# A change to a kernel

A Trainium2 kernel in raw Bass. Each change is traced through the code before it is run; then its result is given, and at the end why.

## The inputs

From the reference program:

~~~python
kernel_name = 'mk_seq_postln_d4_jaxref_r8_19e0b3'
~~~

The reference program's inputs, by name, type and shape:

~~~text
L0_attn_x: float32 [16, 256, 128]
L0_attn_Wq: float32 [6, 128, 128]
L0_attn_bq: float32 [6, 128]
L0_attn_Wk: float32 [6, 128, 128]
L0_attn_bk: float32 [6, 128]
L0_attn_Wv: float32 [6, 128, 128]
L0_attn_bv: float32 [6, 128]
L0_attn_Wo: float32 [6, 128, 128]
L0_attn_bo: float32 [6, 128]
L0_attn_W1: float32 [6, 128, 512]
L0_attn_b1: float32 [6, 512]
L0_attn_W2: float32 [6, 512, 128]
L0_attn_b2: float32 [6, 128]
L0_attn_ln1_g: float32 [6, 128]
L0_attn_ln1_b: float32 [6, 128]
L0_attn_ln2_g: float32 [6, 128]
L0_attn_ln2_b: float32 [6, 128]
L0_attn_lnf_g: float32 [128]
L0_attn_lnf_b: float32 [128]
L0_ffn_shared_w1: float32 [512, 128]
L0_ffn_shared_w2: float32 [128, 512]
L0_ffn_experts_w1: float32 [8, 512, 128]
L0_ffn_experts_w2: float32 [8, 128, 512]
L0_ffn_gate_w: float32 [8, 128]
L1_attn_p20_decay_log: float32 [64]
L1_attn_p20_theta: float32 [64]
L1_attn_ctrl_W: float32 [128, 544]
L1_attn_ctrl_b: float32 [544]
L1_attn_p20c_W: float32 [128, 384]
L1_attn_qconv_w: float32 [128, 4]
L1_attn_kconv_w: float32 [128, 4]
L1_attn_vconv_w: float32 [128, 4]
L1_attn_mnorm_scale: float32 [8]
L1_attn_vnorm_scale: float32 [128]
L1_attn_ramp_logit: float32 [128]
L1_attn_out_W: float32 [256, 128]
L1_attn_out_b: float32 [128]
L1_ffn_w_gate: float32 [352, 128]
L1_ffn_w_up: float32 [352, 128]
L1_ffn_w_down: float32 [128, 352]
L2_attn_Wq: float32 [128, 128]
L2_attn_bq: float32 [128]
L2_attn_Wk: float32 [128, 32]
L2_attn_bk: float32 [32]
L2_attn_Wv: float32 [128, 32]
L2_attn_bv: float32 [32]
L2_attn_Wc: float32 [32, 64]
L2_attn_We: float32 [64, 32]
L2_attn_Wo: float32 [128, 128]
L2_attn_bo: float32 [128]
L2_attn_gamma: float32 [128]
L2_attn_beta: float32 [128]
L2_ffn_w1_w: float32 [512, 128]
L2_ffn_w1_s: float32 [512]
L2_ffn_w2_w: float32 [512, 128]
L2_ffn_w2_s: float32 [512]
L2_ffn_h1_w: float32 [512, 512]
L2_ffn_h1_s: float32 [512]
L2_ffn_h2_w: float32 [512, 512]
L2_ffn_h2_s: float32 [512]
L2_ffn_w3_w: float32 [128, 512]
L2_ffn_w3_s: float32 [128]
L3_attn_Wq: float32 [128, 128]
L3_attn_Wk: float32 [128, 128]
L3_attn_Wv: float32 [128, 128]
L3_attn_Wo: float32 [128, 128]
L3_ffn_w_freq_real: float32 [128, 128]
L3_ffn_w_freq_imag: float32 [128, 128]
L3_ffn_bias: float32 [128]
~~~

## The kernel

This version passes the check below. Parts that the changes do not touch are left out, as marked.

~~~python
from contextlib import ExitStack
import numpy as np
import concourse.bass as bass
from concourse import mybir
ALU = mybir.AluOpType
ACT = mybir.ActivationFunctionType
AX_X = mybir.AxisListType.X
F32 = mybir.dt.float32
BF16 = mybir.dt.bfloat16
U32 = mybir.dt.uint32
P = 128
SEQS, S, D = 16, 256, 128
# ... lines 13 to 119 left out
HEADS, HD, HT = 16, 8, 4
# ... lines 121 to 152 left out
        V = self.c.nc.vector
# ... lines 154 to 181 left out
def encoder(c, base):
    nc = c.nc
    with ExitStack() as ctx:
# ... lines 185 to 209 left out
        s_init, s_zero, s_rows_in = sem("init"), sem("zeroed"), sem("bit_rows_loaded")
# ... lines 211 to 302 left out
        def _(pool):
            G = nc.gpsimd
            none = no[:].broadcast_to([P, GROUP])
            nought = no[:].unsqueeze(2).broadcast_to([P, JT, HEADS])
# ... lines 307 to 327 left out
            def hold(layer, half, g):
# ... lines 329 to 336 left out
                G.tensor_tensor(held[:, half, g % 2], c.H[:, grp(g)], bias.broadcast_to([P, GROUP]), ALU.add).then_inc(s_held[half], 1)
# ... lines 338 to 343 left out
            G.memset(v[:], 0.0).then_inc(s_zero, 1)
            pool.wait_ge(s_zero, 1)
# ... lines 346 to 670 left out
        def _(dve):
# ... lines 672 to 679 left out
            def move_v(layer, nxt, g, b):
                dve.wait_ge(s_vp, at(layer, GROUPS, g + 1, nxt))
                s = SEQ_G * g % SLOTS
                for i in range(SEQ_G):
                    bias = LQ["bv"].rearrange("p (h d) -> p h d", d=HD).unsqueeze(1).broadcast_to([P, JT, HEADS, HD])
# ... lines 685 to 696 left out
            def scale_masked(layer, u):
                dve.wait_ge(s_u, at(layer, SEQS, u + 1))
                dve.wait_ge(s_fallen, at(layer, SEQS, u + 1))
                f = fallen[:, u % 2].unsqueeze(2).broadcast_to([P, JT * HEADS, VW])
                V.tensor_tensor(masked[:, u % 2], misc[:, 0:JT * HEADS * VW].rearrange("p (h v) -> p h v", v=VW), f, ALU.mult).then_inc(s_masked, 1)
            def normalise(layer, u, half):
# ... lines 703 to 716 left out
                V.tensor_tensor(out, num[:, half, :, :, 1:VW], rec[:, half].unsqueeze(3).broadcast_to([P, JT, hh, HD]), ALU.mult).then_inc(s_att, 1)
# ... lines 718 to 789 left out
            V.tensor_tensor(h, h, W["pos"].unsqueeze(1).broadcast_to([P, SEQS, S]), ALU.add).then_inc(N2.s_done, GROUPS)
# ... lines 791 to 923 left out
def rope_attention(c, base):
    nc = c.nc
    with ExitStack() as ctx:
# ... lines 927 to 947 left out
        s_init, s_zero, s_rows_in, s_neg = sem("init"), sem("zeroed"), sem("ones_loaded"), sem("mask_ready")
# ... lines 949 to 1014 left out
        def _(pool):
            G = nc.gpsimd
            none = no[:].broadcast_to([P, GROUP])
            nought = no[:].unsqueeze(2).broadcast_to([P, JT, HEADS])
# ... lines 1019 to 1047 left out
            G.memset(v[:], 0.0).then_inc(s_zero, 1)
            pool.wait_ge(s_zero, 1)
# ... lines 1050 to 1072 left out
        def _(pe):
# ... lines 1074 to 1081 left out
            def fill(u, f):
# ... lines 1083 to 1096 left out
                T_.matmul(ps[:, :, kw - P:kw], c.ident_bf[:], neg[:, 0:1].broadcast_to([P, n, P]), start=False, stop=True,
# ... lines 1098 to 1103 left out
            def scores_t(u, T, ch):
# ... lines 1105 to 1112 left out
                for g in range(0, 4, 2 + 2 * ch):
                    n = 2 + 2 * ch
                    last = T_.matmul(p2[ch][:, g:g + n, 0:P], c.ident_bf[:], neg[:, 1:2].broadcast_to([P, n, P]), start=False, stop=True,
# ... lines 1116 to 1232 left out
        def _(dve):
# ... lines 1234 to 1247 left out
            def normalise(u, half):
# ... lines 1249 to 1257 left out
                V.tensor_tensor(out, sums[:, :, :, 1:VW], rec[:, half].unsqueeze(3).broadcast_to([P, JT, hh, HD]), ALU.mult).then_inc(s_att, 1)
# ... lines 1259 to 1360 left out
def experts(c, base):
    nc = c.nc
    with ExitStack() as ctx:
# ... lines 1364 to 1427 left out
        def _(dve):
            W.wait(dve)
            with dve.Fori(0, GROUPS) as i:
# ... lines 1431 to 1437 left out
                mine = logits[:].unsqueeze(3).broadcast_to(full)
                other = logits[:].unsqueeze(2).broadcast_to(full)
                nc.vector.tensor_tensor(above[:], other, mine, ALU.is_gt)
                step(2, nc.vector.tensor_tensor(equal[:], other, mine, ALU.is_equal))
                before = W["before"].rearrange("p (a b) -> p a b", a=EXPERTS).unsqueeze(1).broadcast_to(full)
# ... lines 1443 to 1447 left out
                step(6, nc.vector.tensor_tensor(shifted[:], logits[:], top[:].unsqueeze(2).broadcast_to(three), ALU.subtract))
# ... lines 1449 to 1452 left out
                step(10, nc.vector.tensor_tensor(gates[:], weight[:], total[:].unsqueeze(2).broadcast_to(three), ALU.mult))
# ... lines 1454 to 1484 left out
class Quantiser:
# ... lines 1486 to 1492 left out
    def run(self, dve, n, x, out, done):
# ... lines 1494 to 1497 left out
        bc = lambda a: a.unsqueeze(2).broadcast_to([P, B, BLK])
# ... lines 1499 to 1625 left out
def linear_attention(c, base):
    nc = c.nc
    with ExitStack() as ctx:
# ... lines 1629 to 1670 left out
        def _(pool):
# ... lines 1672 to 1674 left out
            for k in SLOTS_K:
                if 0 <= k < GROUPS:
# ... lines 1677 to 1681 left out
                    q_t = qf[:, k % 2, 3].rearrange("p (j h d) -> p j h d", j=KVH, d=HD).unsqueeze(3).broadcast_to(shape)
                    s_t = last_sums[:].rearrange("p (j v d) -> p j v d", j=KVH, d=HD).unsqueeze(2).broadcast_to(shape)
# ... lines 1684 to 1686 left out
                if 0 <= k + 1 < GROUPS:
# ... lines 1688 to 1693 left out
                    for s in range(2):
                        k_s = kf[:, s * n * HD:(s + 1) * n * HD].rearrange("p (j d) -> p j d", d=HD).unsqueeze(2).broadcast_to([P, n, VW, HD])
                        v_s = v1[:, s * n:(s + 1) * n].unsqueeze(3).broadcast_to([P, n, VW, HD])
# ... lines 1697 to 1788 left out
        def _(dve):
# ... lines 1790 to 1820 left out
            def products(g, t):
# ... lines 1822 to 1827 left out
                q_t = qf[:, g % 2, t].rearrange("p (j h d) -> p j h d", j=KVH, d=HD).unsqueeze(3).broadcast_to(shape)
                s_t = bank[2 + t][:, 0:PAIR].rearrange("p (j v d) -> p j v d", j=KVH, d=HD).unsqueeze(2).broadcast_to(shape)
# ... lines 1830 to 1841 left out
            def divide(g):
# ... lines 1843 to 1851 left out
                V.tensor_tensor(att[:].rearrange("p t (h d) -> p (t h) d", h=HEADS), flat[:, :, 1:VW],
                                rec[:].unsqueeze(2).broadcast_to([P, TILES * HEADS, HD]), ALU.mult).then_inc(s_att, 1)
# ... lines 1854 to 2011 left out
def delta_rule(c, base):
    nc = c.nc
    with ExitStack() as ctx:
# ... lines 2015 to 2017 left out
        q_all, k_all, ka_all, dec_all = (sb(n, [P, SEQS, S]) for n in ("q_all", "k_all", "ka_all", "dec_all"))
# ... lines 2019 to 2022 left out
        delta_inputs(c, base, W, q_all, k_all, ka_all, dec_all, bv_all, pn_all)
        delta_scan(c, W, q_all, k_all, ka_all, dec_all, bv_all)
        delta_output(c, base, W, pn_all, bv_all)
    return base + GROUPS
def delta_inputs(c, base, W, q_all, k_all, ka_all, dec_all, bv_all, pn_all):
    nc = c.nc
    with ExitStack() as ctx:
# ... lines 2030 to 2053 left out
        both = lambda a: a[:].unsqueeze(1).broadcast_to([P, SEQ_G, S])
# ... lines 2055 to 2091 left out
        def _(dve):
# ... lines 2093 to 2123 left out
            with dve.Fori(0, GROUPS) as i:
# ... lines 2125 to 2158 left out
                step(n, V.tensor_copy(dec_all[:, ds(i * SEQ_G, SEQ_G), :], seqs(gates[:, 0])))
# ... lines 2160 to 2173 left out
                n += 1
                step(n, V.tensor_copy(k_all[:, ds(i * SEQ_G, SEQ_G), :], seqs(zin[:])))
                n += 1
                step(n, V.tensor_tensor(ka_all[:, ds(i * SEQ_G, SEQ_G), :], seqs(zin[:]), seqs(gates[:, 1]), ALU.mult))
                assert n == DVE_N, n
                dve.wait_ge(s_moved, i + 1)
                V.memset(tmp[:, 0:1], 0.0).then_inc(s_out, 1)
        @block.scalar
        def _(act):
            W.wait(act)
            SC = nc.scalar
            act.wait_ge(s_tab, 11)
            SC.activation(half_sin[:], sin[:], ACT.Sin).then_inc(s_trig, 1)
            SC.activation(half_cos[:], turns[:], ACT.Sin).then_inc(s_trig, 1)
            SC.activation(w[:, 12:13], W["decay"], ACT.Exp).then_inc(s_dec, 1)
            act.wait_ge(s_dec, 1)
            SC.activation(w[:, 11:12], w[:, 12:13], ACT.Exp, scale=-1.0).then_inc(s_dec, 1)
            SC.activation(ramp[:], W["ramp"], ACT.Sigmoid).then_inc(s_trig, 1)
            act.wait_ge(s_fill, 1)
            with act.Fori(0, GROUPS) as i:
                def do(k, *a, **kw):
                    SC.activation(*a, **kw).then_inc(s_act, 1)
                for j in range(3):
                    act.wait_ge(s_pe, i * PE_N + (2 + j))
                    do(1 + j, padded[:, j, :, 3:S + 3], seqs(bank[2 + j]), ACT.Identity, bias=W["bctrl"][:, j:j + 1])
                act.wait_ge(s_pe, i * PE_N + 5)
                do(4, gates[:, 0], bank[5], ACT.Sigmoid, bias=W["bctrl"][:, 3:4])
                act.wait_ge(s_pe, i * PE_N + 6)
                do(5, gates[:, 1], bank[6], ACT.Sigmoid, bias=W["bctrl"][:, 4:5])
                act.wait_ge(s_dve, i * DVE_N + 7)
                do(6, sq[:], y[:], ACT.Square)
                act.wait_ge(s_pe, i * PE_N + 8)
                do(7, root[:], bank[7], ACT.Sqrt, scale=1.0 / D, bias=W["eps"])
                for j in range(3):
                    act.wait_ge(s_dve, i * DVE_N + (9 + 4 * (j + 1)))
                    do(8 + j, conv[:, j], conv[:, j], ACT.Silu)
                for j in range(2):
                    act.wait_ge(s_dve, i * DVE_N + (22 + j))
                    if j == 1:
                        act.wait_ge(s_pe, i * PE_N + 12)
                    do(11 + 2 * j, sq[:], conv[:, j], ACT.Square)
                    act.wait_ge(s_pe, i * PE_N + (12 + j))
                    if j == 1:
                        act.wait_ge(s_dve, i * DVE_N + 28)
                    do(12 + 2 * j, root[:], bank[7], ACT.Sqrt, bias=W["eps"])
def delta_scan(c, W, q_all, k_all, ka_all, dec_all, bv_all):
    nc = c.nc
    with ExitStack() as ctx:
        own = []
        def sem(n):
            own.append(nc.alloc_semaphore(name="rule_" + n))
            return own[-1]
        def sb(n, shape, dt=F32): return ctx.enter_context(nc.sbuf_tensor("rule_" + n, shape, dt))
        PAIRS, BLOCK, ERRS = S // 2, 8, 4
        BLOCKS = PAIRS // BLOCK
        first = lambda a: a[:, :, 0:S].rearrange("p b (i t) -> p b i t", t=2)[:, :, :, 0]
        second = lambda a: a[:, :, 0:S].rearrange("p b (i t) -> p b i t", t=2)[:, :, :, 1]
        qk = sb("qk", [P, SEQS, PAIRS])
        u = sb("u", [P, SEQS, PAIRS])
        states = sb("states", [P, 2, SEQS, HD])
        against = sb("against", [P, 2, 2, SEQS, HD])
        terms = sb("terms", [P, 3, SEQS, HD])
        asked = sb("asked", [P, 2, BLOCK, 2, SEQS, HD])
        share = sb("share", [P, 2, BLOCK, SEQS, HD])
        wanted = sb("wanted", [P, 2, 2 * BLOCK, SEQS, HD])
        s_zero, s_pre, s_gram, s_ready = sem("zeroed"), sem("prepared"), sem("gram_ready"), sem("vectors_ready")
        s_state, s_against, s_err, s_terms, s_decayed = sem("state_ready"), sem("against_ready"), sem("error_ready"), sem("terms_ready"), sem("decayed")
        s_asked, s_share, s_wanted, s_placed, s_read, s_kept = (sem("asked_ready"), sem("share_ready"), sem("wanted_spread"), sem("wanted_placed"),
                                                               sem("read_ready"), sem("read_kept"))
        bank = c.bank
        errs = [bank[b][:, 0:2 * SEQS * HD].rearrange("p (t b v) -> p t b v", t=2, b=SEQS) for b in range(ERRS)]
        read = [bank[4 + b][:, 0:2 * BLOCK * SEQS].rearrange("p (i t b) -> p i t b", t=2, b=SEQS) for b in range(2)]
        gram = [bank[b].rearrange("p (b i) -> p b i", b=SEQS // 4) for b in range(4)]
        quarter = lambda a, n: a[:, 4 * n:4 * n + 4]
        over = lambda a: a.unsqueeze(3).broadcast_to([P, 2, SEQS, HD])
        pair = lambda a, t: a[:, :, t:t + 2].rearrange("p b t -> p t b")
        ctx.callback(nc.all_engine_barrier)
        ctx.callback(nc.clear_and_free_semaphores, own)
        block = ctx.enter_context(nc.Block())
        @block.gpsimd
# ... lines 2254 to 2259 stand in the diff
            def place(i):
                pe.wait_ge(s_wanted, HD * (i // BLOCK + 1))
                if i >= ERRS:
                    pe.wait_ge(s_share, i - ERRS + 1)
                n = i % BLOCK
                T_.matmul(bank[i % ERRS][:, 0:2 * SEQS * HD], W["bones"], wanted[:, i // BLOCK % 2, 2 * n:2 * n + 2].rearrange("p t b v -> p (t b v)"),
                          start=True, stop=True).then_inc(s_placed, 1)
            def gather(n, v):
                if v == 0:
                    pe.wait_ge(s_asked, BLOCK * (n + 1))
                    pe.wait_ge(s_share, BLOCK * (n + 1))
                    if n >= 2:
                        pe.wait_ge(s_kept, 2 * (n - 1))
                lhs = W["gather"][:, v * P:(v + 1) * P]
                T_.matmul(read[n % 2], lhs, asked[:, n % 2, :, :, :, v], start=(v == 0), stop=True, skip_group_check=(v > 0))
                last = T_.matmul(read[n % 2][:, :, 1], lhs, share[:, n % 2, :, :, v], start=False, stop=True, skip_group_check=True)
                if v == HD - 1:
                    last.then_inc(s_read, 1)
            pe.wait_ge(s_pre, 2)
            for n in range(4):
                last = T_.matmul(bank[n], W["bones"], quarter(u, n).rearrange("p b i -> p (b i)"), start=True, stop=True)
            last.then_inc(s_gram, 1)
            pe.wait_ge(s_ready, 1)
            place(0)
            place(1)
            for i in range(PAIRS):
                pe.wait_ge(s_against, i + 1)
                T_.matmul(bank[i % ERRS][:, 0:2 * SEQS * HD], W["minus_bones"], against[:, i % 2].rearrange("p t b v -> p (t b v)"),
                          start=False, stop=True, skip_group_check=True).then_inc(s_err, 1)
                if i + 2 < PAIRS:
                    place(i + 2)
                if i > BLOCK:
                    gather((i - 1) // BLOCK - 1, (i - 1) % BLOCK)
            gather(BLOCKS - 2, HD - 1)
            for v in range(HD):
                gather(BLOCKS - 1, v)
            pe.wait_ge(s_asked, PAIRS + 1)
            pe.wait_ge(s_kept, 2 * (BLOCKS - 1))
            for v in range(HD):
                last = T_.matmul(read[0][:, 0, 0], W["gather"][:, v * P:(v + 1) * P], asked[:, 0, 0, 0, :, v], start=(v == 0), stop=True,
                                 skip_group_check=(v > 0))
            last.then_inc(s_read, 1)
        @block.vector
        def _(dve):
            V = nc.vector
            V.tensor_tensor(qk[:], first(q_all), first(k_all), ALU.mult).then_inc(s_pre, 1)
            V.tensor_tensor(u[:], second(ka_all), first(k_all), ALU.mult).then_inc(s_pre, 1)
            dve.wait_ge(s_pre, 2)
            V.tensor_tensor(second(ka_all), second(ka_all), first(dec_all), ALU.mult).then_inc(s_pre, 1)
            V.tensor_tensor(first(q_all), first(q_all), first(dec_all), ALU.mult).then_inc(s_pre, 1)
            V.tensor_tensor(first(k_all), first(k_all), second(dec_all), ALU.mult).then_inc(s_pre, 1)
            dve.wait_ge(s_pre, 5)
            V.tensor_tensor(second(dec_all), second(dec_all), first(dec_all), ALU.mult).then_inc(s_pre, 1)
            dve.wait_ge(s_gram, 1)
            for n in range(4):
                V.tensor_tensor(quarter(u, n), gram[n], quarter(second(k_all), n), ALU.mult).then_inc(s_pre, 1)
            dve.wait_ge(s_pre, 10)
            V.tensor_tensor(first(k_all), first(k_all), u[:], ALU.subtract).then_inc(s_ready, 1)
            dve.wait_ge(s_ready, 1)
# ... lines 2319 to 2324 stand in the diff
                    .then_inc(s_against, 1)
            def ask(i):
                S0, n = states[:, i % 2], i // BLOCK
                if i % BLOCK == 0 and n >= 2:
                    dve.wait_ge(s_read, n - 1)
                if i == 0:
                    V.tensor_copy(asked[:, 0, 0, 1], S0).then_inc(s_asked, 1)
                elif i < PAIRS:
                    V.tensor_tensor(asked[:, n % 2, i % BLOCK], S0.unsqueeze(1).broadcast_to([P, 2, SEQS, HD]), over(pair(q_all, 2 * i - 1)), ALU.mult)\
                        .then_inc(s_asked, 1)
                else:
                    V.tensor_tensor(asked[:, n % 2, 0, 0], S0, q_all[:, :, S - 1:S].broadcast_to([P, SEQS, HD]), ALU.mult).then_inc(s_asked, 1)
            def give(i):
                V.tensor_tensor(share[:, i // BLOCK % 2, i % BLOCK], errs[i % ERRS][:, 0], qk[:, :, i:i + 1].broadcast_to([P, SEQS, HD]), ALU.mult)\
                    .then_inc(s_share, 1)
            for i in range(PAIRS):
# ... lines 2341 to 2348 stand in the diff
                dve.wait_ge(s_err, i + 1)
                V.tensor_tensor(terms[:, 0:2], errs[i % ERRS], over(pair(k_all, 2 * i)), ALU.mult).then_inc(s_terms, 1)
                dve.wait_ge(s_terms, i + 1)
                dve.wait_ge(s_decayed, i + 1)
                dve.wait_ge(s_asked, i + 1)
                V.tensor_reduce(states[:, (i + 1) % 2], terms[:].rearrange("p j b v -> p b v j"), AX_X, ALU.add).then_inc(s_state, 1)
            dve.wait_ge(s_state, PAIRS)
            ask(PAIRS)
            give(PAIRS - 1)
        @block.scalar
        def _(act):
            A = nc.scalar
            def spread(n):
                if n >= 2:
                    act.wait_ge(s_placed, BLOCK * (n - 1))
                for v in range(HD):
                    A.activation(wanted[:, n % 2, :, :, v], bv_all[:, :, 2 * BLOCK * n:2 * BLOCK * (n + 1)].rearrange("p b t -> p t b"), ACT.Copy,
                                 scale=W["diagonal"][:, v:v + 1]).then_inc(s_wanted, 1)
            W.wait(act)
            spread(0)
            spread(1)
            for n in range(BLOCKS):
                if n + 2 < BLOCKS:
                    spread(n + 2)
                act.wait_ge(s_read, n + 1)
                t = 2 * BLOCK * n
                act.wait_ge(s_wanted, HD * min(n + 2, BLOCKS))
                A.activation(bv_all[:, :, t:t + 2 * BLOCK].rearrange("p b (i t) -> p i t b", t=2)[:, :, 0], read[n % 2][:, :, 1], ACT.Copy).then_inc(s_kept, 1)
                i0 = 1 if n == 0 else 0
                t += 2 * i0 - 1
                A.activation(bv_all[:, :, t:t + 2 * (BLOCK - i0)].rearrange("p b (i t) -> p i t b", t=2)[:, :, 0], read[n % 2][:, i0:, 0], ACT.Copy)\
                    .then_inc(s_kept, 1)
            act.wait_ge(s_read, BLOCKS + 1)
            A.activation(bv_all[:, :, S - 1], read[0][:, 0, 0], ACT.Copy).then_inc(s_kept, 1)
def delta_output(c, base, W, pn_all, o_all):
    nc = c.nc
    with ExitStack() as ctx:
        def sem(n): return c.sem("dout_" + n)
        def sb(n, shape, dt=F32): return ctx.enter_context(nc.sbuf_tensor("dout_" + n, shape, dt))
        o, pn, sq, root, inv, nr = (sb(n, [P, GROUP]) for n in ("o", "pn", "sq", "root", "inv", "nr"))
        gate, y = sb("gate", [P, TILES, D]), sb("y", [P, TILES, D])
        s_o, s_sq, s_sum, s_root, s_inv, s_nr = sem("o_fetched"), sem("squared"), sem("summed"), sem("root_ready"), sem("inv_ready"), sem("normed")
        s_gp, s_gate, s_out, s_y0, s_y = sem("gate_product"), sem("gate_ready"), sem("projected"), sem("gated"), sem("y_ready")
        bank = c.bank
        block = ctx.enter_context(nc.Block())
        @block.gpsimd
        def _(pool):
            with pool.Fori(0, GROUPS) as i:
                fetch_group(c, pool, i + base, i)
                norm_pool(c, pool, i + base)
        @block.scalar
        def _(act):
            with act.Fori(0, GROUPS) as i:
                act.wait_ge(c.s_cur, i + (base + 1))
                nc.scalar.activation(o[:].rearrange("p (b t) -> p b t", b=SEQ_G), o_all[:, ds(i * SEQ_G, SEQ_G), :], ACT.Copy).then_inc(s_o, 1)
                nc.scalar.activation(pn[:], pn_all[:, ds(i * GROUP, GROUP)], ACT.Copy).then_inc(s_o, 1)
                act.wait_ge(s_o, i * 2 + 2)
                nc.scalar.activation(sq[:], o[:], ACT.Square).then_inc(s_sq, 1)
                act.wait_ge(s_sum, i + 1)
                nc.scalar.activation(root[:], bank[1], ACT.Sqrt, scale=1.0 / HD, bias=W["eps"]).then_inc(s_root, 1)
                act.wait_ge(s_gp, i + 1)
                nc.scalar.activation(gate[:].rearrange("p t d -> p (t d)"), bank[2], ACT.Sigmoid).then_inc(s_gate, 1)
                norm_scalar(c, act, i + base, ds(i * GROUP, GROUP))
        @block.tensor
        def _(pe):
            with pe.Fori(0, GROUPS) as i:
                pe.wait_ge(c.s_cur, i + (base + 1))
                for t in range(TILES):
                    sl = slice(t * P, (t + 1) * P)
                    nc.tensor.matmul(bank[2][:, sl], c.cur[:, sl], W["gate"], start=True, stop=False)
                    nc.tensor.matmul(bank[2][:, sl], c.ones[0:1, 0:P], W["bgate"][0:1], start=False, stop=True)
                    last = nc.tensor.transpose(bank[4][:, sl], c.cur[:, sl], c.ident)
                last.then_inc(s_gp, 1)
                pe.wait_ge(s_sq, i + 1)
                nc.tensor.matmul(bank[1], W["bones"], sq[:], start=True, stop=True).then_inc(s_sum, 1)
                pe.wait_ge(s_nr, i + 1)
                for t in range(TILES):
                    sl = slice(t * P, (t + 1) * P)
                    nc.tensor.matmul(bank[3][:, sl], nr[:, sl], W["out"][:, 0:P], start=True, stop=False)
                    nc.tensor.matmul(bank[3][:, sl], pn[:, sl], W["out"][:, P:2 * P], start=False, stop=False)
# ... lines 2429 to 2519 left out
def _host(inp):
# ... lines 2521 to 2560 left out
    for l in range(LAYERS):
        out[f"layerq{l}"] = {"wq": by_dim(g("Wq")[l]), "wk": by_dim(g("Wk")[l]), "wv": g("Wv")[l], "bq": col(by_dim(g("bq")[l])),
                             "bk": col(by_dim(g("bk")[l])), "bv": np.broadcast_to(g("bv")[l], (P, D))}
# ... lines 2564 to 2570 left out
    out["s2"] = {"w1": w1.transpose(2, 0, 1).reshape(P, -1),
                 "w2": w2.transpose(2, 0, 1).reshape(FC, P, EXPERTS + 1, D).transpose(1, 2, 0, 3).reshape(P, -1),
                 "gate": m("gate_w").T,
                 "before": np.broadcast_to((e8[None, :] < e8[:, None]).reshape(1, -1), (P, EXPERTS * EXPERTS))}
# ... lines 2575 to 2584 left out
    out["s3"] = {"theta": col(np.repeat(d1("p20_theta"), 2)), "decay": col(np.repeat(d1("p20_decay_log"), 2)),
# ... lines 2586 to 2593 left out
                 "eps": np.full((P, 1), 1e-6), "time": np.broadcast_to(idx[None, :], (P, S)), "bones": bones, "minus_bones": -bones,
# ... lines 2595 to 2641 left out
~~~

## The check

Each version is built for the chip and then run in the instruction-level simulator with its race detector on. The run must end, and the outputs must be finite and agree with the reference within bounds. A version can fail by a data race, a semaphore race, a deadlock, NaN or inf, wrong values, a read of memory that it has not written, or a refusal by the build. The simulator fills memory that was never written with NaN and refuses most reads of bytes that still belong to an earlier tile.

## Change 1, to the kernel above

~~~diff
--- before.py
+++ after.py
@@ -2254,6 +2254,13 @@
         def _(pool):
             nc.gpsimd.memset(states[:, 0], 0.0)
             nc.gpsimd.memset(asked[:, 0, 0], 0.0).then_inc(s_zero, 1)
+            pool.wait_ge(s_zero, 1)
+            pool.wait_ge(s_ready, 1)
+            for i in range(PAIRS):
+                if i:
+                    pool.wait_ge(s_state, i)
+                nc.gpsimd.tensor_tensor(terms[:, 2], states[:, i % 2], dec_all[:, :, 2 * i + 1:2 * i + 2].broadcast_to([P, SEQS, HD]), ALU.mult)\
+                    .then_inc(s_decayed, 1)
         @block.tensor
         def _(pe):
             T_ = nc.tensor
@@ -2319,6 +2326,8 @@
             dve.wait_ge(s_zero, 1)
             def meet(i):
                 S0 = states[:, i % 2]
+                if i:
+                    dve.wait_ge(s_decayed, i)
                 if i >= 2:
                     dve.wait_ge(s_err, i - 1)
                 V.tensor_tensor(against[:, i % 2], S0.unsqueeze(1).broadcast_to([P, 2, SEQS, HD]), over(pair(ka_all, 2 * i)), ALU.mult)\
@@ -2341,8 +2350,6 @@
                 if i:
                     dve.wait_ge(s_state, i)
                 meet(i)
-                V.tensor_tensor(terms[:, 2], states[:, i % 2], dec_all[:, :, 2 * i + 1:2 * i + 2].broadcast_to([P, SEQS, HD]), ALU.mult)\
-                    .then_inc(s_decayed, 1)
                 ask(i)
                 if i:
                     give(i - 1)
~~~

### Trace

1. Hunks in order.
 - Hunk 1 (Pool): after the two memsets, adds `pool.wait_ge(s_zero, 1)`, `pool.wait_ge(s_ready, 1)` and a loop over PAIRS = 256 // 2 = 128. Each trip waits on `s_state`, reads `states[:, i % 2]` and column 2i+1 of `dec_all`, writes `terms[:, 2]` and increments `s_decayed`.
 - Hunk 2 (DVE, `meet`): adds `dve.wait_ge(s_decayed, i)` for i > 0.
 - Hunk 3 (DVE main loop): removes the same product, with its increment of `s_decayed`.

2. Legality of the moved operation. `states[:, i % 2]` is [128, 16, 8]. The `dec_all` slice is [128, 16, 1], broadcast to [128, 16, 8], and `terms[:, 2]` is [128, 16, 8]. All three come from `sb`, so they are SBUF tensors in F32. The Trainium skill's GPSIMD page bars PSUM, and no operand lies there. All names (`PAIRS`, `dec_all`, `s_ready`, `s_state`) are set before the block.

3. First trip: is `states[:, 0]` zeroed before Pool reads it? The memset of `states[:, 0]` carries no increment; the next memset, of `asked[:, 0, 0]`, raises `s_zero`. The skill's GPSIMD page says that consecutive Pool instructions do not synchronise the eight cores, but each core runs its own instructions in order on its own 16 partitions. `s_zero` rises once all cores have finished the second memset, hence also the first. `pool.wait_ge(s_zero, 1)` therefore covers both, and the reader uses the same partitions.

4. First trip: is `dec_all` final? DVE rewrites its odd columns in `V.tensor_tensor(second(dec_all), second(dec_all), first(dec_all), ALU.mult).then_inc(s_pre, 1)`. That is the sixth increment of `s_pre`: two, then three, then this one. The four `quarter` products bring the count to 10. `dve.wait_ge(s_pre, 10)` needs every one of them complete, and only then comes the subtraction that raises `s_ready`. Pool's wait on `s_ready` thus follows the rewrite. No later printed line of this scan writes `dec_all`.

5. Trips by hand, read-after-write.
 - i = 0: Pool has no `s_state` wait, writes `terms[:, 2]`, and `s_decayed` becomes 1. DVE runs `meet(0)` and `ask(0)`, waits `s_err` 1, writes `terms[:, 0:2]`, then waits `s_terms` 1, `s_decayed` 1 and `s_asked` 1. The reduce writes `states[:, 1]`; `s_state` = 1.
 - i = 64: Pool waits `s_state` 64, so the reduce of trip 63 into `states[:, 0]` has landed. It reads slot 0 and raises `s_decayed` to 65. DVE waits for 65 before its reduce.
 - i = 127: Pool waits 127, reads slot 1, raises `s_decayed` to 128. DVE waits 128, and the reduce writes slot 0.
 The reduce always has the third term of its own trip.

6. Can Pool overwrite `terms[:, 2]` while a reduce still reads it? Trip i of Pool writes after `pool.wait_ge(s_state, i)`, which needs the completion of reduce i-1, the last reader. The concurrent DVE write is `terms[:, 0:2]`, disjoint bytes.

7. Can a reduce overwrite a state that Pool still reads? Reduce i writes slot (i+1) % 2, read last by Pool trip i-1. `dve.wait_ge(s_decayed, i + 1)` includes that trip. For the other readers of that slot, `meet(i-1)` finished before `s_err` reached i, and `ask(i-1)` is under `s_asked`. Neither relied on the removed product.

8. Semaphores. `s_decayed` now has one source, Pool, and every increment waits on `s_state`, so counts rise one by one. The new wait in `meet(i)`, `s_decayed` ≥ i, is already met, since reduce i-1 waited for the same value. `s_ready` is raised once, and a second waiter beside PE is harmless. The clear of `own` comes at exit, after the block; Pool's last increment is consumed by DVE before its last reduce, and Pool's last wait needs only 127.

9. Cycle? Pool i needs reduce i-1; reduce i-1 needs Pool i-1 and PE's `s_err` i. PE needs `s_against` i, which needs `meet(i-1)`, whose new wait asks only for Pool i-2. PE's `place` and `gather` do not depend on Pool beyond this. Before trip 0, `s_ready` depends on PE's `s_gram` and DVE alone. The chain goes strictly backwards in i.

10. Weighing. The arithmetic is the same F32 product, with only its engine changed, so values should hold. The riskiest new access is Pool's single-slot write to `terms[:, 2]` across engines; `pool.wait_ge(s_state, i)` closes it on one side and `dve.wait_ge(s_decayed, i + 1)` on the other. The forecast is a pass.

Verdict before the run: it passes the check (chance of passing: 95 in 100).

### Result

The version passed the check. It also gave the right result on a Trainium2 chip.

## Why change 1 passed

A near version failed with a data race:

~~~text
RaceCondition: Single-core race (core 0)
READ(rule_states) without proper synchronization with prior op WRITE(rule_states) which is Pool instruction #836, but this READ is only synchronized with Pool instructions through #835.
Prior Instruction I-32889 :  PL Memset out=[dt.float32@rule_states_set:[[256, 128], [1, 128]]] mode=Const constant=0 
Current Instruction I-32892 :  PL TensorTensor wait:S[rule_vectors_ready]>=1 out=[dt.float32@rule_terms_set+256:[[384, 128], [1, 128]]] in=[dt.float32@rule_states_set:[[256, 128], [1, 128]], dt.float32@del_dec_all_set+1:[[4096, 128], [256, 16], [0, 8]]] op=AluOpType.mult  update:S[rule_decayed]++1
~~~

From that version to this one:

~~~diff
--- before.py
+++ after.py
@@ -2255,4 +2255,5 @@
             nc.gpsimd.memset(states[:, 0], 0.0)
             nc.gpsimd.memset(asked[:, 0, 0], 0.0).then_inc(s_zero, 1)
+            pool.wait_ge(s_zero, 1)
             pool.wait_ge(s_ready, 1)
             for i in range(PAIRS):
~~~

The weakest place is Pool's first product: for i = 0 there is no `s_state` wait, and it reads `states[:, 0]`, which Pool itself has just zeroed. That memset carries no increment. The next one does: `nc.gpsimd.memset(asked[:, 0, 0], 0.0).then_inc(s_zero, 1)`. The added `pool.wait_ge(s_zero, 1)` makes the product follow it, and so the earlier memset too.

The near version differs only in lacking this line. Its message names the Memset of `rule_states`, I-32889, and the TensorTensor I-32892, whose sole printed wait is `rule_vectors_ready` ≥ 1. `s_ready` is raised by DVE before DVE reaches `dve.wait_ge(s_zero, 1)`, so it proves nothing about Pool's memset. The rule, that program order on Pool does not replace a wait, comes from the message. The skill's GPSIMD page warns only of partitions that a different core wrote. Both operands here cover all 128 partitions, so by that page each core rereads its own share, and the message is stricter. Whether the near version would go wrong on the chip was not run.

For i > 0, `pool.wait_ge(s_state, i)` orders the state read and the reuse of `terms[:, 2]`. The reduce's `dve.wait_ge(s_decayed, i + 1)` holds until the third term is written and the state slot about to be overwritten has been read.

The trace in hindsight. The forecast was right. Step 3 decided it, closing the first read of `states[:, 0]` with `pool.wait_ge(s_zero, 1)`, the very line whose absence fails the near version. Steps 5 to 7 cover the later trips; their slots and counts at 0, 64 and 127 recount correctly, as do the ten increments of `s_pre` in step 4.

Step 8 is false in "a second waiter beside PE": DVE also has `dve.wait_ge(s_ready, 1)`, so Pool is the third waiter. The conclusion stands, since `s_ready` is raised once. Step 1 ("Each trip waits on `s_state`") and step 8 ("every increment waits on `s_state`") are also false for trip 0, which `if i:` exempts, as step 5 itself says. The counts still rise one by one, because trip 1 waits for reduce 0, which waits for trip 0's increment.

Step 10 ranks `terms[:, 2]` as the riskiest access, while the near run shows the first state read to be the one that fails. The pass settles in the simulator the doubts over legality, ordering and a cycle; the separate chip result confirms right values there.

To carry over. When a product moves to Pool and reads a buffer that an earlier Pool memset in the same block filled, check for an explicit drain or a Pool wait on a semaphore raised by that memset or by a later Pool compute instruction; a wait on another engine's semaphore does not serve unless that engine had waited for the memset, directly or through other engines.
